# A change to a kernel

A Trainium2 kernel in raw Bass for eight cores. Each change is traced through the code before it is run; then its result is given, and at the end why.

## The inputs

The reference program's inputs, by name, type and shape, before any split over the cores:

~~~text
L0_attn_hidden_states: float32 [2, 4096, 2048]
L0_attn_Wq: float32 [2048, 2048]
L0_attn_Wk: float32 [2048, 512]
L0_attn_Wv: float32 [2048, 512]
L0_attn_Wo: float32 [2048, 2048]
L0_ffn_gate_w: int32 [8192, 2048]
L0_ffn_gate_scale: float32 [8192]
L0_ffn_up_w: int32 [8192, 2048]
L0_ffn_up_scale: float32 [8192]
L0_ffn_down_w: int32 [2048, 8192]
L0_ffn_down_scale: float32 [2048]
~~~

## The kernel

This version passes the check below. Parts that the changes do not touch are left out, as marked.

~~~python
import contextlib
import numpy as np
import ml_dtypes
import concourse.bass as bass
import concourse.mybir as mybir
from concourse.bass_utils import run_bass_kernel_spmd
F32 = mybir.dt.float32
BF16 = mybir.dt.bfloat16
F16 = mybir.dt.float16
I32 = mybir.dt.int32
U16 = mybir.dt.uint16
AF = mybir.ActivationFunctionType
ALU = mybir.AluOpType
AX = mybir.AxisListType
B, S, D = 2, 4096, 2048
HQ, HKV, HD = 16, 4, 128
NCORES = 8
T = 1024
HALO = 512
TK = T + HALO
KC = D // 128
IC = 8192 // 128
NQT = T // 128
EPS = 1e-5
BIG = 1.0e30
HALF = 32
NP = IC // 2
HP = NP // 2
FIN = 12
NIT = HQ * NQT
NPR = 8
LAG = 13
PLAG = 11
NQU = 28
SB0 = 16512
KB = 1024
def build_nc():
    nc = bass.Bass("TRN2", target_bir_lowering=False)
    x_own = nc.dram_tensor("x_own", [KC, 128, T], F32, kind="ExternalInput")
    x_halo = nc.dram_tensor("x_halo", [128, KC * HALO], F32, kind="ExternalInput")
    x_res = nc.dram_tensor("x_res", [NQT, 128, D], F32, kind="ExternalInput")
    masks = nc.dram_tensor("masks", [128, 512], BF16, kind="ExternalInput")
    later = nc.dram_tensor("later", [128, 128], U16, kind="ExternalInput")
    parts = nc.dram_tensor("parts", [128, 1024], BF16, kind="ExternalInput")
    wq_os = nc.dram_tensor("wq_os", [HQ, 128, 2048], F32, kind="ExternalInput")
    wk_os = nc.dram_tensor("wk_os", [HKV, 128, 2048], F32, kind="ExternalInput")
    wv_ks = nc.dram_tensor("wv_ks", [KC, 128, 512], F32, kind="ExternalInput")
    wo_bs = nc.dram_tensor("wo_bs", [4, 128, HQ * 512], F32, kind="ExternalInput")
    wg_is = nc.dram_tensor("wg_is", [IC, 128, 2048], I32, kind="ExternalInput")
    wu_is = nc.dram_tensor("wu_is", [IC, 128, 2048], I32, kind="ExternalInput")
    wd_bs = nc.dram_tensor("wd_bs", [4, 16, 128, 2048], I32, kind="ExternalInput")
    gu_scl = nc.dram_tensor("gu_scl", [128, 128], F32, kind="ExternalInput")
    d_scl = nc.dram_tensor("d_scl", [128, D], F32, kind="ExternalInput")
    ident = nc.dram_tensor("ident", [128, 128], BF16, kind="ExternalInput")
    y1s = nc.dram_tensor("y1s", [NQT, 128, D], F32)
    y_out = nc.dram_tensor("y", [NQT, 128, D], F32, kind="ExternalOutput")
    def at(name, cols, dt, off):
        return nc.alloc_sbuf_tensor_at(name, [128, cols], dt, offset=SB0 + off)
# ... lines 59 to 63 left out
    kT = at("kT", HKV * TK, BF16, 92 * KB)
# ... lines 65 to 67 left out
    msk = at("msk", 512, BF16, 136 * KB)
    prt = at("prt", 1024, BF16, 137 * KB)
    ltr = at("ltr", 128, U16, 139 * KB)
    prb_off = [136 * KB + 6400 + 1280 * i for i in range(6)] + [192 * KB + 512 + 5120 + 1280 * i for i in range(2)]
    prb = [at(f"prb{i}", 512, BF16, prb_off[i]) for i in range(NPR)]
    pT_off = [150 * KB, 155 * KB, 192 * KB + 512]
    pT = [at(f"pT{i}", 5 * 512, BF16, pT_off[i]) for i in range(3)]
    attn = at("attn", HQ * T, BF16, 160 * KB)
# ... lines 76 to 98 left out
    idn = at("idn", 128, BF16, o + 8704)
    mins = [at(f"mins{i}", 1, F32, o + 8960 + 32 * i) for i in range(8)]
# ... lines 101 to 114 left out
    def hcols(c, a, n):
        return ht[c // 4][:, T * (c % 4) + a:T * (c % 4) + a + n]
    with contextlib.ExitStack() as ctx:
        ps = [ctx.enter_context(nc.psum_tensor(f"ps{i}", [128, 1024], F32)) for i in range(4)]
        def bank(b):
            return ps[b // 2][:, 512 * (b % 2):512 * (b % 2) + 512]
        def sem(name):
            return ctx.enter_context(nc.semaphore(name))
# ... lines 123 to 132 left out
        ld_wd = [sem(f"ld_wd{i}") for i in range(4)]
        st_sp = [sem(f"st_sp{i}") for i in range(2)]
        ld_yb = sem("ld_yb")
        st_yb = [sem(f"st_yb{i}") for i in range(2)]
        ld_sy = [sem(f"ld_sy{i}") for i in range(4)]
        ld_wf = [sem(f"ld_wf{i}") for i in range(2)]
        st_y = sem("st_y")
        pe_p, pe_sc, pe_pv, pe_q = sem("pe_p"), sem("pe_sc"), sem("pe_pv"), sem("pe_q")
        pe_wo, pe_m, pe_wd, pe_dt, pe_f = (sem("pe_wo"), sem("pe_m"), sem("pe_wd"), sem("pe_dt"), sem("pe_f"))
        ve_p, ve_min, ve_rec, ve_pv = sem("ve_p"), sem("ve_min"), sem("ve_rec"), sem("ve_pv")
        ve_fold, ve_part = sem("ve_fold"), sem("ve_part")
        po_nm = sem("po_nm")
        ld_pt = [sem(f"ld_pt{i}") for i in range(8)]
        ve_wo, ve_bn, ve_ag, ve_eps, ve_rs, ve_nm, ve_y7 = (sem("ve_wo"), sem("ve_bn"), sem("ve_ag"), sem("ve_eps"),
                                                            sem("ve_rs"), sem("ve_nm"), sem("ve_y7"))
        ve_t3, ve_t2, ve_t4, ve_t1, ve_cw, ve_s = (sem("ve_t3"), sem("ve_t2"), sem("ve_t4"), sem("ve_t1"),
                                                   sem("ve_cw"), sem("ve_s"))
        ve_b, ve_u2, ve_u3, ve_c21, ve_u4, ve_c22, ve_c12 = (sem("ve_b"), sem("ve_u2"), sem("ve_u3"), sem("ve_c21"),
                                                             sem("ve_u4"), sem("ve_c22"), sem("ve_c12"))
        ve_h, ve_cd, ve_dx, ve_da, ve_cf = sem("ve_h"), sem("ve_cd"), sem("ve_dx"), sem("ve_da"), sem("ve_cf")
        ac_p, ac_exp, ac_q, ac_sd, ac_y1, ac_cw, ac_a, ac_sil, ac_yn = (
            sem("ac_p"), sem("ac_exp"), sem("ac_q"), sem("ac_sd"), sem("ac_y1"), sem("ac_cw"), sem("ac_a"),
            sem("ac_sil"), sem("ac_yn"))
        ve_fx, ve_fa, ve_fb, ve_fg, ve_fr, ve_fn, ve_y2 = (
# ... lines 157 to 159 left out
        def qunit(u):
            if u < 4:
                return u, 1
            return 4 + (u - 4) // 8 * 4 + u % 4, (u - 4) // 4 % 2
        Q2, Q3, Q1, Q4 = 0, 2, 4, 6
        def rslot(p, m, r):
            return 4 * (p % 2) + 2 * r + m
        def cslot(p, q, m):
            return (8 * p + q + m) % 12
        def cfree(e, p, k):
            c = 8 * p + k
            if c >= 12:
                q, kk = (c - 12) // 8, (c - 12) % 8
                e.wait_ge(pe_m, 14 * q + (4, 5, 6, 7, 10, 11, 12, 13)[kk] + 1)
            elif k in (2, 3) or c >= 6:
                e.wait_ge(pe_wo, 32)
        def wpos(b, j):
            if (b, j) == (0, 7):
                return 9
            if b == 1 and j < 2:
                return 7 + j
            return 8 * b + j
# ... lines 182 to 184 left out
        WA = 32
        NW = len(slabs)
        @block.tensor
        def _(t):
            def free(b, r):
                if r == 2 or r == 3:
                    t.wait_ge(ve_p, 8 * (r - 1) + b + 1)
                elif b % 2 == 0:
                    t.wait_ge(ve_p, (0, 4, 0, 0, 24)[r] + b // 2 + 1)
                else:
                    t.wait_ge(ac_p, (0, 4, 0, 0, 8)[r] + b // 2 + 1)
            for q in range(2):
                for k in range(8 * q, 8 * q + 8):
                    t.wait_ge(ld_xv[k], 32)
                    for j in range(8):
# ... lines 200 to 203 left out
                        if k == 8 * q + 7:
                            mm.then_inc(pe_p, 1)
                for g in range(HKV):
                    t.wait_ge(ld_wk[q][min(g, 2)], 16 if g < 2 else 32)
                    for tt in range(2):
                        free(2 * g + tt, 2 * q)
                        for k in range(8 * q, 8 * q + 8):
                            mm = t.matmul(bank(2 * g + tt), wk[:, 2048 * g + 128 * k:2048 * g + 128 * k + 128],
                                          xo[:, T * k + 512 * tt:T * k + 512 * tt + 512],
                                          start=(k == 8 * q), stop=(k == 8 * q + 7))
                        mm.then_inc(pe_p, 1)
            for c in range(4):
                t.wait_ge(ld_halo[c // 2], 32)
                for j in range(8):
                    if c == 0:
                        free(j, 3)
                    for k in range(4 * c, 4 * c + 4):
                        xk = xh[:, HALO * k:HALO * k + HALO]
                        if j < 4:
                            mm = t.matmul(bank(j), xk[:, 128 * j:128 * j + 128], wv[:, 512 * k:512 * k + 512],
                                          start=(k == 0), stop=(k == KC - 1))
                        else:
                            mm = t.matmul(bank(j), wk[:, 2048 * (j - 4) + 128 * k:2048 * (j - 4) + 128 * k + 128], xk,
                                          start=(k == 0), stop=(k == KC - 1))
                    if c == 3:
                        mm.then_inc(pe_p, 1)
            for hh in range(4):
                t.wait_ge(ld_wq[hh], 16)
                free(hh, 4)
                for k in range(KC):
                    mm = t.matmul(bank(hh), wq[hh][:, 128 * k:128 * k + 128], xo[:, T * k:T * k + 512],
                                  start=(k == 0), stop=(k == KC - 1))
                mm.then_inc(pe_p, 1)
            def values(m):
                g, qt = m // 8, m % 8
                t.wait_ge(ve_part, 2 * m + 2)
                if m >= 2:
                    t.wait_ge(ve_pv, m - 1)
                for b in range(5):
                    vo = 512 * (qt + b) + 128 * g
                    mm = t.matmul(bank(6 + m % 2), vT[:, vo:vo + 128],
                                  pT[m % 3][:, 512 * b:512 * b + 512], start=(b == 0), stop=(b == 4))
                mm.then_inc(pe_pv, 1)
            def wo_tile(b, j):
                if j == 0 or (b, j) == (1, 2):
                    t.wait_ge(ld_wo[b % 2], (64, 128, 128)[b - 1])
                if b > 1:
                    t.wait_ge(ve_wo, wpos(b - 1, j) + 1)
                elif j < 4:
                    t.wait_ge(ac_exp, NIT)
                elif j < 6:
                    t.wait_ge(ve_wo, wpos(0, j + 2) + 1)
                else:
                    t.wait_ge(ve_pv, 25 + j)
                for h in range(HQ):
                    mm = t.matmul(bank(j), attn[:, T * h + 128 * j:T * h + 128 * j + 128],
                                  wo[b % 2][:, 512 * h:512 * h + 512], start=(h == 0), stop=(h == HQ - 1))
                mm.then_inc(pe_wo, 1)
            t.wait_ge(ld_msk, 64)
            for n in range(NIT + 16):
                if n < NIT:
                    g, qt, hh = n // 32, (n // 4) % 8, n % 4
                    if n < 2:
                        t.wait_ge(ve_p, 29 + n)
                        t.wait_ge(ac_p, 13 + n)
                    if n >= 16 and qt % 4 == 0:
                        t.wait_ge(ac_q, 4 * (n // 16 - 1) + hh + 1)
                    if n >= 2:
                        t.wait_ge(ac_exp, n - 1)
                    ql = qT[g % 2][:, T * hh + 128 * qt:T * hh + 128 * qt + 128]
                    kb = TK * g + 128 * qt
                    sc = ps[n % 2]
                    kl = kT[:, kb:kb + 640].rearrange("p (b q) -> p b q", b=5)
                    t.matmul(sc[:, 256:512].rearrange("p (b q) -> p b q", b=2), ql, kl[:, 0:5:4, :],
                             start=True, stop=(qt >= 4))
                    if qt < 4:
                        t.matmul(sc[:, 256:384], idn[:, :], msk[:, 0:128], start=False, stop=True)
                    mm = t.matmul(sc[:, 512:896], ql, kT[:, kb + 128:kb + 512], start=True, stop=(qt >= 3))
                    if qt < 3:
                        mw = 128 * (3 - qt)
                        mm = t.matmul(sc[:, 512:512 + mw], idn[:, :], msk[:, 128:128 + mw],
                                      start=False, stop=True)
                    mm.then_inc(pe_sc, 1)
                if n >= LAG and n % 4 == LAG % 4 and n - LAG < NIT - 4:
                    values((n - LAG) // 4)
                if n == NIT + 12:
                    wo_tile(1, 0)
                    wo_tile(1, 1)
                    values(NIT // 4 - 1)
                if n < 4 * NQU:
                    u = n // 4
# ... lines 295 to 299 left out
                    for k in range(4 * (n % 4), 4 * (n % 4) + 4):
                        mm = t.matmul(bank(4 + u % 2), wq[h % 12][:, 128 * k:128 * k + 128],
                                      xo[:, T * k + 512 * tt:T * k + 512 * tt + 512],
                                      start=(k == 0), stop=(k == KC - 1))
                    if n % 4 == 3:
                        mm.then_inc(pe_q, 1)
                else:
                    j, part = (n - 4 * NQU) // 4, n % 4
                    if part == 0:
                        t.wait_ge(ld_wo[0], 64)
                        if j < 2:
                            t.wait_ge(ac_q, NQU - 1 + j)
                        else:
                            t.wait_ge(ve_wo, j - 1)
                    if part == 3:
                        t.wait_ge(ve_pv, 25 + j)
                    for h in range(4 * part, 4 * part + 4):
                        mm = t.matmul(bank(4 + j % 2), attn[:, T * h + 128 * j:T * h + 128 * j + 128],
                                      wo[0][:, 512 * h:512 * h + 512], start=(h == 0), stop=(h == HQ - 1))
                    if part == 3:
                        mm.then_inc(pe_wo, 1)
            for b in range(1, 4):
                for j in range(2 if b == 1 else 0, NQT):
                    wo_tile(b, j)
            def empty(p, x):
                if p % HP == 0 and x < 8:
                    if p == 0:
                        t.wait_ge(ve_wo, 24 + x + 1)
                    else:
                        t.wait_ge(ve_dx, 24 + x + 1)
                    return
                q, y = (14 * p + x - 8) // 14, (14 * p + x - 8) % 14
                reader = (ac_a, ve_b, ve_u2, ve_u3, ve_c21, ve_c22, ve_c12)[y // 2]
                t.wait_ge(reader, 2 * q + y % 2 + 1)
            def product(p, x, w, y):
                for k in range(8):
                    mm = t.matmul(bank((14 * p + x) % 8), w[:, 128 * k:128 * k + 128],
                                  y[:, 512 * k:512 * k + 512], start=(k == 0), stop=(k == 7))
                mm.then_inc(pe_m, 1)
            def pair(p):
                for m in range(2):
                    t.wait_ge(ac_cw, 2 * p + m + 1)
                    empty(p, m)
                    if p == 0 and m == 0:
                        for j in range(4):
                            t.wait_ge(ld_tr[j], 16)
# ... lines 346 to 380 left out
            def down(lo, hi, q):
                for d in range(lo, hi):
                    _, b, ss = stages[d]
                    for n, s in enumerate(ss):
# ... lines 385 to 388 left out
                        for j in range(8):
# ... lines 390 to 404 left out
                            if n == len(ss) - 1:
                                mm.then_inc(pe_dt, 1)
                            if n < len(ss) - 1 and j == 7:
                                mm.then_inc(pe_wd, 1)
            for p in range(HP):
                pair(p)
# ... lines 411 to 414 left out
            for j in range(NQT):
                for b in range(4):
# ... lines 417 to 430 left out
                    if (j, b) == (NQT - 1, 3):
                        t.wait_ge(ve_fx, 25)
                        for q in range(2):
                            for c in range(FIN):
                                w = wdf[9 + c // 4][:, 512 * (c % 4) + 256 * q:512 * (c % 4) + 256 * q + 256]
                                mm = t.matmul(bank(7 - 7 * q)[:, 0:256],
                                              hcols(20 + c, 128 * j, 128), w, start=(c == 0), stop=(c == FIN - 1))
                            mm.then_inc(pe_f, 1)
                    else:
                        mm.then_inc(pe_f, 1)
        def slab_read(e, w):
            d, _, _ = slabs[w]
            if w == first_slab[d] + len(stages[d][2]) - 1:
                e.wait_ge(pe_dt, 8 * d + 8)
            else:
                e.wait_ge(pe_wd, w + 1 - d)
        @block.vector
        def _(v):
            def cen2(p, m):
                r = rslot(p, m, 1)
                v.wait_ge(ld_gu[r], 16 * (p // 2 + 1))
                v.tensor_scalar(raw[r][:, :], raw[r][:, :], -128.0, None, ALU.add).then_inc(ve_cw, 1)
            def quarter(p, m, i, k):
                return raw[rslot(p, m, i - 1)][:, 1024 * (k - 1):1024 * k]
            def sum1(p, m):
                v.wait_ge(ve_cw, 2 * p + m + 1)
                cfree(v, p, Q1 + m)
                if p > 0:
                    v.wait_ge(ve_s, 8 * p)
                v.tensor_tensor(cmb[cslot(p, Q1, m)][:, :], quarter(p, m, 2, 1), quarter(p, m, 2, 2),
                                ALU.add).then_inc(ve_s, 1)
            def sum2(p, m):
                v.wait_ge(ac_cw, 2 * p + m + 1)
                v.wait_ge(ve_s, 8 * p + m + 1)
                cfree(v, p, Q2 + m)
                v.tensor_tensor(cmb[cslot(p, Q2, m)][:, :], cmb[cslot(p, Q1, m)][:, :], quarter(p, m, 1, 1),
                                ALU.subtract).then_inc(ve_s, 1)
            def sum3(p, m):
                cfree(v, p, Q3 + m)
                v.tensor_tensor(cmb[cslot(p, Q3, m)][:, :], quarter(p, m, 1, 1), quarter(p, m, 2, 1),
                                ALU.subtract).then_inc(ve_s, 1)
            def sum4(p, m):
                v.wait_ge(ve_s, 8 * p + 2 + m + 1)
                cfree(v, p, Q4 + m)
                v.tensor_tensor(cmb[cslot(p, Q4, m)][:, :], quarter(p, m, 1, 2), cmb[cslot(p, Q2, m)][:, :],
                                ALU.subtract).then_inc(ve_s, 1)
            def cen_wd(w):
                v.wait_ge(ld_wd[w % 4], 16 * (w // 4 + 1))
                v.tensor_scalar(wd[w % 4][:, :], wd[w % 4][:, :], -128.0, None, ALU.add).then_inc(ve_cd, 1)
            def cen_wf(n):
                v.wait_ge(ld_wf[n // 6], 96)
                v.tensor_scalar(wdf[n][:, :], wdf[n][:, :], -128.0, None, ALU.add).then_inc(ve_cf, 1)
            for j in range(0, 8, 2):
                v.wait_ge(pe_p, j + 1)
                v.tensor_copy(pv[j][:, :], bank(j)).then_inc(ve_p, 1)
            for j in range(0, 8, 2):
                v.wait_ge(pe_p, 8 + j + 1)
                v.tensor_copy(pk[j][:, :], bank(j)).then_inc(ve_p, 1)
            for j in range(8):
                v.wait_ge(pe_p, 16 + j + 1)
                if j % 2 == 0:
                    v.wait_ge(ve_p, j // 2 + 1)
                else:
                    v.wait_ge(ac_p, j // 2 + 1)
                v.tensor_tensor(vT[:, 512 * (4 + j):512 * (4 + j) + 512], pv[j][:, :], bank(j),
                                ALU.add).then_inc(ve_p, 1)
            for j in range(8):
                v.wait_ge(pe_p, 24 + j + 1)
                if j % 2 == 0:
                    v.wait_ge(ve_p, 4 + j // 2 + 1)
                else:
                    v.wait_ge(ac_p, 4 + j // 2 + 1)
                a = TK * (j // 2) + HALO + 512 * (j % 2)
                v.tensor_tensor(kT[:, a:a + 512], pk[j][:, :], bank(j), ALU.add).then_inc(ve_p, 1)
            for j in (0, 2):
                v.wait_ge(pe_p, 32 + j + 1)
                v.tensor_copy(vT[:, 512 * j:512 * j + 512], bank(j)).then_inc(ve_p, 1)
            for g in (0, 2):
                v.wait_ge(pe_p, 36 + g + 1)
                v.tensor_copy(kT[:, TK * g:TK * g + HALO], bank(4 + g)).then_inc(ve_p, 1)
            for hh in (0, 2):
                v.wait_ge(pe_p, 40 + hh + 1)
                v.tensor_scalar(qT[0][:, T * hh:T * hh + 512], bank(hh), -1.0 / HD, None,
                                ALU.mult).then_inc(ve_p, 1)
            def attn_out(m):
                g, qt = m // 8, m % 8
                v.wait_ge(pe_pv, m + 1)
                out = attn[:, T * 4 * g:T * 4 * g + 4 * T].rearrange("p (h q) -> p h q", h=4)
                v.tensor_copy(out[:, :, 128 * qt:128 * qt + 128],
                              bank(6 + m % 2).rearrange("p (h q) -> p h q", h=4)).then_inc(ve_pv, 1)
            def add_wo(b, j):
                if b == 0:
                    v.wait_ge(ld_xr0[j], 16)
                else:
                    v.wait_ge(ld_xr[b - 1][j // 4], 64)
                v.wait_ge(pe_wo, wpos(b, j) + 1)
                sl = Sx[j][:, 512 * b:512 * b + 512]
                v.tensor_tensor(sl, sl, bank(j if b > 0 else 4 + j % 2), ALU.add).then_inc(ve_wo, 1)
            def own_keys(m):
                for r in range(4):
                    v.wait_ge(ld_pt[4 * (m % 2) + r], 16 * (m // 2 + 1))
                v.tensor_tensor(pT[m % 3][:, 2048:2560], pT[m % 3][:, 0:512], prt[:, 0:512],
                                ALU.mult).then_inc(ve_part, 1)
            def far_keys(m):
                v.wait_ge(ve_part, 2 * m + 1)
                v.tensor_tensor(pT[m % 3][:, 0:512], pT[m % 3][:, 0:512], prt[:, 512:1024],
                                ALU.mult).then_inc(ve_part, 1)
            v.wait_ge(ld_msk, 64)
            for n in range(NIT + 14):
                if n < NIT:
                    sc = ps[n % 2]
                    v.wait_ge(pe_sc, n + 1)
                    v.copy_predicated(sc[:, 384:512], ltr[:, :], sc[:, 256:384]).then_inc(ve_fold, 1)
                if n >= PLAG and n % 4 == PLAG % 4 and n - PLAG < NIT:
                    own_keys((n - PLAG) // 4)
                if n < NIT:
                    v.wait_ge(ve_fold, n + 1)
                    v.tensor_reduce(mins[n % 8][:, :], sc[:, 384:896], AX.X, ALU.min).then_inc(ve_min, 1)
                if n >= PLAG and n % 4 == PLAG % 4 and n - PLAG < NIT:
                    far_keys((n - PLAG) // 4)
                if 1 <= n < NIT + 1:
                    m = n - 1
                    v.wait_ge(ac_exp, m + 1)
                    v.reciprocal(rec[m % 8][:, :], sums[m % 8][:, :]).then_inc(ve_rec, 1)
                if n > LAG and n % 4 == (LAG + 1) % 4 and n - LAG - 1 < NIT - 4:
                    attn_out((n - LAG - 1) // 4)
                if n >= 117 and n % 4 == 1:
                    add_wo(0, (n - 117) // 4)
            add_wo(1, 0)
            add_wo(1, 1)
            attn_out(NIT // 4 - 1)
            add_wo(0, NQT - 1)
            for j in range(NQT):
                v.wait_ge(ve_wo, wpos(0, j) + 1)
                v.bn_stats(bst[j][:, 0:6], Sx[j][:, 0:512]).then_inc(ve_bn, 1)
            for b in range(1, 3):
                for j in range(NQT):
                    if b > 1 or j > 1:
                        add_wo(b, j)
                    v.wait_ge(ve_wo, wpos(b, j) + 1)
                    v.bn_stats(bst[j][:, 6 * b:6 * b + 6], Sx[j][:, 512 * b:512 * b + 512]).then_inc(ve_bn, 1)
                    if b == 2 and j >= 6:
                        cen2(0, j - 6)
            for m in range(2):
# ... lines 575 to 596 left out
            def tok(buf, j):
                return buf.rearrange("p (k q) -> p k q", k=8)[:, :, 128 * j:128 * j + 128]
            yB11, yB21 = yA[:, 0:4096], yA[:, 4096:8192]
            yB12, yB22 = yC[:, 0:4096], yC[:, 4096:8192]
            def t3_t2(j):
                v.wait_ge(ld_tr[4 + j], 16 if j < 3 else 32)
                v.tensor_tensor(tok(yT3[:, :], j), tok(yB22, j), tok(yB12, j), ALU.subtract).then_inc(ve_t3, 1)
                v.wait_ge(ve_t3, j + 1)
                if j == 0:
                    for i in range(4):
                        v.wait_ge(ld_tr[i], 16)
                v.tensor_tensor(tok(yT2[:, :], j), tok(yT3[:, :], j), tok(yB11, j), ALU.add).then_inc(ve_t2, 1)
            def c11(p, m):
                v.wait_ge(pe_m, 14 * p + 2 + m + 1)
                v.wait_ge(ac_a, 2 * p + m + 1)
                if p > 0:
                    if m == 0:
                        v.wait_ge(ac_sil, 4 * p - 3)
                    else:
                        v.wait_ge(ve_h, 4 * p - 3)
                if p == HP:
                    v.wait_ge(st_yb[0], 256)
                v.tensor_tensor(rb[m][:, :], ra[m][:, :], bank((14 * p + 2 + m) % 8), ALU.add).then_inc(ve_b, 1)
            def u2(p, m):
                v.wait_ge(pe_m, 14 * p + 4 + m + 1)
                v.wait_ge(ve_b, 2 * p + m + 1)
                v.tensor_tensor(ra[m][:, :], ra[m][:, :], bank((14 * p + 4 + m) % 8), ALU.add).then_inc(ve_u2, 1)
            def u3(p, m):
                v.wait_ge(pe_m, 14 * p + 6 + m + 1)
                v.wait_ge(ve_u2, 2 * p + m + 1)
                if p > 0:
                    if m == 0:
                        v.wait_ge(ac_sil, 4 * p - 1)
                    else:
                        v.wait_ge(ve_h, 4 * p - 1)
                if p == HP:
                    v.wait_ge(st_yb[1], 256)
                v.tensor_tensor(rc[m][:, :], ra[m][:, :], bank((14 * p + 6 + m) % 8), ALU.add).then_inc(ve_u3, 1)
            def c21(p, m):
                v.wait_ge(pe_m, 14 * p + 8 + m + 1)
                v.wait_ge(ve_u3, 2 * p + m + 1)
                if p > 0:
                    if m == 0:
                        v.wait_ge(ac_sil, 4 * p - 2)
                    else:
                        v.wait_ge(ve_h, 4 * p - 2)
                v.tensor_tensor(rd[m][:, :], rc[m][:, :], bank((14 * p + 8 + m) % 8),
                                ALU.subtract).then_inc(ve_c21, 1)
            def u4_c22(p, m):
                v.wait_ge(pe_m, 14 * p + 10 + m + 1)
                v.wait_ge(ve_u3, 2 * p + m + 1)
                v.tensor_tensor(ra[m][:, :], ra[m][:, :], bank((14 * p + 10 + m) % 8), ALU.add).then_inc(ve_u4, 1)
                v.wait_ge(ve_c21, 2 * p + m + 1)
                v.tensor_tensor(rc[m][:, :], rc[m][:, :], bank((14 * p + 10 + m) % 8), ALU.add).then_inc(ve_c22, 1)
            def c12(p, m):
                v.wait_ge(pe_m, 14 * p + 12 + m + 1)
                v.wait_ge(ve_u4, 2 * p + m + 1)
                v.tensor_tensor(ra[m][:, :], ra[m][:, :], bank((14 * p + 12 + m) % 8), ALU.add).then_inc(ve_c12, 1)
# ... lines 655 to 751 left out
            def evac(d, j, b):
                v.wait_ge(pe_dt, 8 * d + j + 1)
                if 8 * d + j >= 2:
                    v.wait_ge(ve_da, 8 * d + j - 1)
                v.tensor_tensor(tmp[j % 2][:, :], bank(j), dsc[:, 512 * b:512 * b + 512],
                                ALU.mult).then_inc(ve_dx, 1)
            def accum(d, j, b):
                v.wait_ge(ve_dx, 8 * d + j + 1)
                if d < 4:
                    v.wait_ge(ac_yn, 8 * d + j + 1)
                    sl = ybk[j][:, :]
                else:
                    v.wait_ge(ld_sy[b], 128)
                    sl = Sy[j][:, 512 * b:512 * b + 512]
                v.tensor_tensor(sl, sl, tmp[j % 2][:, :], ALU.add).then_inc(ve_da, 1)
# ... lines 767 to 796 left out
            NF = 4 * NQT
            def stats(n):
                j, b = n // 4, n % 4
                v.wait_ge(po_fa, n + 1)
                dst = bsl if j == NQT - 1 else bst[j]
                v.bn_stats(dst[:, 6 * b:6 * b + 6], Sy[j][:, 512 * b:512 * b + 512]).then_inc(ve_fb, 1)
            def norm(j):
                v.wait_ge(ve_fb, 4 * j + 4 if j < NQT - 1 else 4 * j + 5)
                v.bn_aggr(mv[j][:, :], bst[j][:, :] if j < NQT - 1 else bsl[:, :]).then_inc(ve_fg, 1)
                v.wait_ge(ac_fs, j + 1)
                v.reciprocal(rs[j][:, :], sd[j][:, :]).then_inc(ve_fr, 1)
                v.wait_ge(ve_fr, j + 1)
                v.scalar_tensor_tensor(nm[j][:, :], mv[j][:, 0:1], -1.0, rs[j][:, :], ALU.mult,
                                       ALU.mult).then_inc(ve_fn, 1)
# ... lines 811 to 843 left out
        def _(s):
            for j in range(1, 8, 2):
                s.wait_ge(pe_p, j + 1)
                s.copy(pv[j][:, :], bank(j)).then_inc(ac_p, 1)
            for j in range(1, 8, 2):
                s.wait_ge(pe_p, 8 + j + 1)
                s.copy(pk[j][:, :], bank(j)).then_inc(ac_p, 1)
            for j in (1, 3):
                s.wait_ge(pe_p, 32 + j + 1)
                s.copy(vT[:, 512 * j:512 * j + 512], bank(j)).then_inc(ac_p, 1)
            for g in (1, 3):
                s.wait_ge(pe_p, 36 + g + 1)
                s.copy(kT[:, TK * g:TK * g + HALO], bank(4 + g)).then_inc(ac_p, 1)
            for hh in (1, 3):
                s.wait_ge(pe_p, 40 + hh + 1)
                s.activation(qT[0][:, T * hh:T * hh + 512], bank(hh), AF.Copy, bias=0.0,
                             scale=-1.0 / HD).then_inc(ac_p, 1)
            for n in range(NIT):
                if n >= 4 and n % 4 == 0 and n <= 4 * NQU:
                    u = n // 4 - 1
                    h, tt = qunit(u)
                    s.wait_ge(pe_q, u + 1)
                    s.activation(qT[(h // 4) % 2][:, T * (h % 4) + 512 * tt:T * (h % 4) + 512 * tt + 512],
                                 bank(4 + u % 2), AF.Copy, bias=0.0, scale=-1.0 / HD).then_inc(ac_q, 1)
                s.wait_ge(ve_min, n + 1)
                if n >= NPR:
                    s.wait_ge(ld_pt[n % 8], 16 * (n // 8))
                s.activation(prb[n % NPR][:, :], ps[n % 2][:, 384:896], AF.Exp, bias=mins[n % 8][:, :],
                             scale=-1.0, accum_out=sums[n % 8][:, :]).then_inc(ac_exp, 1)
            def spill(j):
                s.dma_start(y1s[j, :, :], Sx[j][:, :]).then_inc(st_sp[min(j // 2, 1)], 16)
            def cen1(p, m):
                r = rslot(p, m, 0)
                s.wait_ge(ld_gu[r], 16 * (p // 2 + 1))
                s.activation(raw[r][:, :], raw[r][:, :], AF.Copy, bias=-128.0, scale=1.0).then_inc(ac_cw, 1)
            def spill_block(j, b):
                s.dma_start(y1s[j, :, 512 * b:512 * b + 512], Sx[j][:, 512 * b:512 * b + 512]).then_inc(st_sp[0], 16)
            for b in range(3):
                s.wait_ge(ve_wo, wpos(b, 0) + 1)
# ... lines 883 to 886 left out
            for n in range(NQT):
                s.wait_ge(ve_ag, n + 1)
                s.activation(sd[n][:, :], mv[n][:, 1:2], AF.Sqrt, bias=eps[:, :]).then_inc(ac_sd, 1)
                if n == 0:
                    spill_block(0, 3)
# ... lines 892 to 894 left out
                e = D if n < NQT - 1 else 1024
                s.activation(y1b[n][:, 0:e], Sx[n][:, 0:e], AF.Identity, bias=nm1[n][:, :],
                             scale=rs1[n][:, :]).then_inc(ac_y1, 1)
            s.wait_ge(ld_scl, 16)
            def copy_a(p, m):
                s.wait_ge(pe_m, 14 * p + m + 1)
                if p > 0:
                    if m == 0:
                        s.wait_ge(ac_sil, 4 * p)
                    else:
                        s.wait_ge(ve_h, 4 * p)
                if p == HP:
                    s.wait_ge(st_yb[0], 256)
                s.copy(ra[m][:, :], bank((14 * p + m) % 8)).then_inc(ac_a, 1)
            def sil_of(p, x):
                i = 2 * p + (0, 1, 1, 0)[x]
                s.wait_ge((ve_b, ve_c21, ve_c22, ve_c12)[x], 2 * p + 1)
                src = (rb, rd, rc, ra)[x][0][:, :]
                if 4 * p + x >= 2:
                    s.wait_ge(ve_h, 4 * p + x - 1)
                if p == HP and x == 0:
                    s.wait_ge(ve_da, 32)
                s.activation(sil[x % 2][:, :], src, AF.Silu, bias=0.0, scale=gus[:, i:i + 1]).then_inc(ac_sil, 1)
            def spair(p):
                copy_a(p, 0)
# ... lines 920 to 946 left out
            for j in range(NQT):
                s.wait_ge(ve_fg, j + 1)
                s.activation(sd[j][:, :], mv[j][:, 1:2], AF.Sqrt, bias=eps[:, :]).then_inc(ac_fs, 1)
                s.wait_ge(ve_fn, j + 1)
                for a, e in ((0, 1024), (1024, 2048)) if j < NQT - 1 else ((1536, 2048),):
                    yl = Sy[j][:, a:e]
                    s.activation(yl, yl, AF.Identity, bias=nm[j][:, :], scale=rs[j][:, :]).then_inc(ac_y2, 1)
                    if j == NQT - 1:
                        s.wait_ge(ac_y2, 2 * j + 1)
                        s.dma_start(y_out[j, :, a:e], yl).then_inc(st_y, 16)
        @block.gpsimd
        def _(g):
            for q in range(2):
# ... lines 960 to 962 left out
                for i in range(HKV):
                    a = 1024 * q
                    g.dma_start(wk[:, 2048 * i + a:2048 * i + a + 1024],
                                wk_os[i, :, a:a + 1024]).then_inc(ld_wk[q][min(i, 2)], 16)
            for i in range(4):
                g.dma_start(xh[:, 4 * HALO * i:4 * HALO * i + 4 * HALO],
# ... lines 969 to 974 left out
            def xr(b, j):
                g.dma_start(Sx[j][:, 512 * b:512 * b + 512],
                            x_res[j, :, 512 * b:512 * b + 512]).then_inc(ld_xr0[j] if b == 0 else ld_xr[b - 1][j // 4], 16)
            for n in range(NIT):
                g.wait_ge(ve_rec, n + 1)
                g.tensor_scalar(prb[n % NPR][:, :], prb[n % NPR][:, :], rec[n % 8][:, :], 1.0, ALU.mult,
                                ALU.mult).then_inc(po_nm, 1)
# ... lines 982 to 1001 left out
            def gu(p, x):
                src = wg_is if x % 2 == 0 else wu_is
                r = 4 * (p % 2) + x
                g.dma_start(raw[r][:, :], src[2 * p + x // 2, :, :]).then_inc(ld_gu[r], 16)
            g.wait_ge(pe_pv, 32)
            for i in range(8):
                g.wait_ge(ld_pt[i], 256)
            for b in range(2, 4):
                g.wait_ge(pe_wo, (10, 16)[b - 2])
# ... lines 1011 to 1023 left out
            def first_free(p):
                g.wait_ge(pe_m, 14 * p + 4)
                g.wait_ge(ve_s, 8 * p + 8)
            def second_free(p):
                g.wait_ge(pe_m, 14 * p + 10)
            def wds(w):
                if w >= 4:
                    slab_read(g, w - 4)
                _, b, sl = slabs[w]
                g.dma_start(wd[w % 4][:, :], wd_bs[b, sl, :, :]).then_inc(ld_wd[w % 4], 16)
# ... lines 1034 to 1056 left out
            def wfs(n):
                g.dma_start(wdf[n][:, :], wd_bs[n // 3, 13 + n % 3, :, :]).then_inc(ld_wf[n // 6], 16)
# ... lines 1059 to 1083 left out
        def _(sy):
            sy.wait_ge(ld_xv[KC - 1], 32)
            sy.dma_start(msk[:, :], masks[:, :]).then_inc(ld_msk, 16)
            sy.dma_start(idn[:, :], ident[:, :]).then_inc(ld_msk, 16)
            sy.dma_start(ltr[:, :], later[:, :]).then_inc(ld_msk, 16)
            sy.dma_start(prt[:, :], parts[:, :]).then_inc(ld_msk, 16)
            for n in range(NIT):
                m = n // 4
                sy.wait_ge(po_nm, n + 1)
                if m >= 3:
                    sy.wait_ge(pe_pv, m - 2)
                out = pT[m % 3][:, :].rearrange("p (b h q) -> p b h q", b=5, h=4)
                sy.dma_start_transpose(out[:, 0:4, n % 4, :], prb[n % NPR][:, :]).then_inc(ld_pt[n % 8], 16)
            sy.wait_ge(pe_pv, 32)
            for i in range(8):
                sy.wait_ge(ld_pt[i], 256)
            sy.dma_start(gus[:, :], gu_scl[:, :]).then_inc(ld_scl, 16)
            for j in range(NQT - 1):
                dst = (yA if j < 4 else yC)[:, :].rearrange("p (k q) -> p k q", k=KC)
                sy.wait_ge(ac_y1, j + 1)
                sy.dma_start_transpose(dst[:, :, 128 * (j % 4):128 * (j % 4) + 128], y1b[j][:, :]).then_inc(ld_tr[j], 16)
            dst = yC[:, :].rearrange("p (k q) -> p k q", k=KC)
# ... lines 1106 to 1143 left out
def _prep_shared(inp):
# ... lines 1145 to 1154 left out
    def oslab(W, oc):
        return np.ascontiguousarray(W.reshape(KC, 128, oc, 128).transpose(2, 1, 0, 3).reshape(oc, 128, KC * 128))
    def islab(W):
        return np.ascontiguousarray(W.reshape(IC, 128, KC, 128).transpose(0, 3, 2, 1).reshape(IC, 128, KC * 128))
# ... lines 1159 to 1165 left out
    parts = np.tile(np.stack([later.T == 0, later.T == 1])[:, :, None, :], (1, 1, 4, 1))
# ... lines 1167 to 1170 left out
def _mk_masks(part):
    return np.full((128, 512), BIG if part == 0 else 0.0, np.float32).astype(ml_dtypes.bfloat16)
def _prep_core(x, c):
    b, part = c // 4, c % 4
    tok0 = T * part
    xb = np.asarray(x)[b]
    x_res = np.ascontiguousarray(xb[tok0:tok0 + T].reshape(NQT, 128, D))
    x_own = np.ascontiguousarray(xb[tok0:tok0 + T].T.reshape(KC, 128, T))
    halo = np.zeros((HALO, D), np.float32)
    if part:
        halo[:] = xb[tok0 - HALO:tok0]
    x_halo = np.ascontiguousarray(halo.T.reshape(KC, 128, HALO).transpose(1, 0, 2).reshape(128, KC * HALO))
    return dict(x_own=x_own, x_res=x_res, x_halo=x_halo, masks=_mk_masks(part))
# ... lines 1184 to 1199 left out
~~~

## The check

Each version is built for the chip and then run in the instruction-level simulator with its race detector on. The run must end, and the outputs must be finite and agree with the reference within bounds. A version can fail by a data race, a semaphore race, a deadlock, NaN or inf, wrong values, a read of memory that it has not written, or a refusal by the build. The simulator fills memory that was never written with NaN and refuses most reads of bytes that still belong to an earlier tile.

## Change 1, to the kernel above

~~~diff
--- before.py
+++ after.py
@@ -139,7 +139,7 @@
         st_y = sem("st_y")
         pe_p, pe_sc, pe_pv, pe_q = sem("pe_p"), sem("pe_sc"), sem("pe_pv"), sem("pe_q")
         pe_wo, pe_m, pe_wd, pe_dt, pe_f = (sem("pe_wo"), sem("pe_m"), sem("pe_wd"), sem("pe_dt"), sem("pe_f"))
-        ve_p, ve_min, ve_rec, ve_pv = sem("ve_p"), sem("ve_min"), sem("ve_rec"), sem("ve_pv")
+        ve_p, ve_min, ve_rec, ac_pv = sem("ve_p"), sem("ve_min"), sem("ve_rec"), sem("ac_pv")
         ve_fold, ve_part = sem("ve_fold"), sem("ve_part")
         po_nm = sem("po_nm")
         ld_pt = [sem(f"ld_pt{i}") for i in range(8)]
@@ -238,7 +238,7 @@
                 g, qt = m // 8, m % 8
                 t.wait_ge(ve_part, 2 * m + 2)
                 if m >= 2:
-                    t.wait_ge(ve_pv, m - 1)
+                    t.wait_ge(ac_pv, m - 1)
                 for b in range(5):
                     vo = 512 * (qt + b) + 128 * g
                     mm = t.matmul(bank(6 + m % 2), vT[:, vo:vo + 128],
@@ -254,7 +254,7 @@
                 elif j < 6:
                     t.wait_ge(ve_wo, wpos(0, j + 2) + 1)
                 else:
-                    t.wait_ge(ve_pv, 25 + j)
+                    t.wait_ge(ac_pv, 25 + j)
                 for h in range(HQ):
                     mm = t.matmul(bank(j), attn[:, T * h + 128 * j:T * h + 128 * j + 128],
                                   wo[b % 2][:, 512 * h:512 * h + 512], start=(h == 0), stop=(h == HQ - 1))
@@ -263,26 +263,25 @@
             for n in range(NIT + 16):
                 if n < NIT:
                     g, qt, hh = n // 32, (n // 4) % 8, n % 4
-                    if n < 2:
-                        t.wait_ge(ve_p, 29 + n)
-                        t.wait_ge(ac_p, 13 + n)
+                    if n == 0:
+                        t.wait_ge(ve_p, 29)
+                        t.wait_ge(ac_p, 14)
+                    if n == 2:
+                        t.wait_ge(ve_p, 30)
                     if n >= 16 and qt % 4 == 0:
                         t.wait_ge(ac_q, 4 * (n // 16 - 1) + hh + 1)
-                    if n >= 2:
-                        t.wait_ge(ac_exp, n - 1)
+                    if n >= 3:
+                        t.wait_ge(ac_exp, n - 2)
                     ql = qT[g % 2][:, T * hh + 128 * qt:T * hh + 128 * qt + 128]
                     kb = TK * g + 128 * qt
-                    sc = ps[n % 2]
-                    kl = kT[:, kb:kb + 640].rearrange("p (b q) -> p b q", b=5)
-                    t.matmul(sc[:, 256:512].rearrange("p (b q) -> p b q", b=2), ql, kl[:, 0:5:4, :],
-                             start=True, stop=(qt >= 4))
+                    sc, far = bank(n % 3), bank(3)[:, 128 * (n % 3):128 * (n % 3) + 128]
+                    t.matmul(far, ql, kT[:, kb:kb + 128], start=True, stop=(qt >= 4))
                     if qt < 4:
-                        t.matmul(sc[:, 256:384], idn[:, :], msk[:, 0:128], start=False, stop=True)
-                    mm = t.matmul(sc[:, 512:896], ql, kT[:, kb + 128:kb + 512], start=True, stop=(qt >= 3))
+                        t.matmul(far, idn[:, :], msk[:, 0:128], start=False, stop=True)
+                    mm = t.matmul(sc, ql, kT[:, kb + 128:kb + 640], start=True, stop=(qt >= 3))
                     if qt < 3:
                         mw = 128 * (3 - qt)
-                        mm = t.matmul(sc[:, 512:512 + mw], idn[:, :], msk[:, 128:128 + mw],
-                                      start=False, stop=True)
+                        mm = t.matmul(sc[:, 0:mw], idn[:, :], msk[:, 128:128 + mw], start=False, stop=True)
                     mm.then_inc(pe_sc, 1)
                 if n >= LAG and n % 4 == LAG % 4 and n - LAG < NIT - 4:
                     values((n - LAG) // 4)
@@ -312,7 +311,7 @@
                         else:
                             t.wait_ge(ve_wo, j - 1)
                     if part == 3:
-                        t.wait_ge(ve_pv, 25 + j)
+                        t.wait_ge(ac_pv, 25 + j)
                     for h in range(4 * part, 4 * part + 4):
                         mm = t.matmul(bank(4 + j % 2), attn[:, T * h + 128 * j:T * h + 128 * j + 128],
                                       wo[0][:, 512 * h:512 * h + 512], start=(h == 0), stop=(h == HQ - 1))
@@ -512,12 +511,6 @@
                 v.wait_ge(pe_p, 40 + hh + 1)
                 v.tensor_scalar(qT[0][:, T * hh:T * hh + 512], bank(hh), -1.0 / HD, None,
                                 ALU.mult).then_inc(ve_p, 1)
-            def attn_out(m):
-                g, qt = m // 8, m % 8
-                v.wait_ge(pe_pv, m + 1)
-                out = attn[:, T * 4 * g:T * 4 * g + 4 * T].rearrange("p (h q) -> p h q", h=4)
-                v.tensor_copy(out[:, :, 128 * qt:128 * qt + 128],
-                              bank(6 + m % 2).rearrange("p (h q) -> p h q", h=4)).then_inc(ve_pv, 1)
             def add_wo(b, j):
                 if b == 0:
                     v.wait_ge(ld_xr0[j], 16)
@@ -526,39 +519,38 @@
                 v.wait_ge(pe_wo, wpos(b, j) + 1)
                 sl = Sx[j][:, 512 * b:512 * b + 512]
                 v.tensor_tensor(sl, sl, bank(j if b > 0 else 4 + j % 2), ALU.add).then_inc(ve_wo, 1)
-            def own_keys(m):
+            def far_keys(m):
                 for r in range(4):
                     v.wait_ge(ld_pt[4 * (m % 2) + r], 16 * (m // 2 + 1))
-                v.tensor_tensor(pT[m % 3][:, 2048:2560], pT[m % 3][:, 0:512], prt[:, 0:512],
+                if m >= 3:
+                    v.wait_ge(pe_pv, m - 2)
+                v.tensor_tensor(pT[m % 3][:, 0:512], pT[m % 3][:, 2048:2560], prt[:, 512:1024],
                                 ALU.mult).then_inc(ve_part, 1)
-            def far_keys(m):
+            def own_keys(m):
                 v.wait_ge(ve_part, 2 * m + 1)
-                v.tensor_tensor(pT[m % 3][:, 0:512], pT[m % 3][:, 0:512], prt[:, 512:1024],
+                v.tensor_tensor(pT[m % 3][:, 2048:2560], pT[m % 3][:, 2048:2560], prt[:, 0:512],
                                 ALU.mult).then_inc(ve_part, 1)
             v.wait_ge(ld_msk, 64)
             for n in range(NIT + 14):
                 if n < NIT:
-                    sc = ps[n % 2]
+                    sc, far = bank(n % 3), bank(3)[:, 128 * (n % 3):128 * (n % 3) + 128]
                     v.wait_ge(pe_sc, n + 1)
-                    v.copy_predicated(sc[:, 384:512], ltr[:, :], sc[:, 256:384]).then_inc(ve_fold, 1)
+                    v.copy_predicated(sc[:, 384:512], ltr[:, :], far).then_inc(ve_fold, 1)
+                if n >= PLAG and n % 4 == PLAG % 4 and n - PLAG < NIT:
+                    far_keys((n - PLAG) // 4)
+                if n < NIT:
+                    v.wait_ge(ve_fold, n + 1)
+                    v.tensor_reduce(mins[n % 8][:, :], sc, AX.X, ALU.min).then_inc(ve_min, 1)
                 if n >= PLAG and n % 4 == PLAG % 4 and n - PLAG < NIT:
                     own_keys((n - PLAG) // 4)
-                if n < NIT:
-                    v.wait_ge(ve_fold, n + 1)
-                    v.tensor_reduce(mins[n % 8][:, :], sc[:, 384:896], AX.X, ALU.min).then_inc(ve_min, 1)
-                if n >= PLAG and n % 4 == PLAG % 4 and n - PLAG < NIT:
-                    far_keys((n - PLAG) // 4)
-                if 1 <= n < NIT + 1:
-                    m = n - 1
+                if 2 <= n < NIT + 2:
+                    m = n - 2
                     v.wait_ge(ac_exp, m + 1)
                     v.reciprocal(rec[m % 8][:, :], sums[m % 8][:, :]).then_inc(ve_rec, 1)
-                if n > LAG and n % 4 == (LAG + 1) % 4 and n - LAG - 1 < NIT - 4:
-                    attn_out((n - LAG - 1) // 4)
                 if n >= 117 and n % 4 == 1:
                     add_wo(0, (n - 117) // 4)
             add_wo(1, 0)
             add_wo(1, 1)
-            attn_out(NIT // 4 - 1)
             add_wo(0, NQT - 1)
             for j in range(NQT):
                 v.wait_ge(ve_wo, wpos(0, j) + 1)
@@ -858,7 +850,17 @@
                 s.wait_ge(pe_p, 40 + hh + 1)
                 s.activation(qT[0][:, T * hh:T * hh + 512], bank(hh), AF.Copy, bias=0.0,
                              scale=-1.0 / HD).then_inc(ac_p, 1)
-            for n in range(NIT):
+            def attn_out(m):
+                g, qt = m // 8, m % 8
+                s.wait_ge(pe_pv, m + 1)
+                out = attn[:, T * 4 * g:T * 4 * g + 4 * T].rearrange("p (h q) -> p h q", h=4)
+                s.copy(out[:, :, 128 * qt:128 * qt + 128],
+                       bank(6 + m % 2).rearrange("p (h q) -> p h q", h=4)).then_inc(ac_pv, 1)
+            for n in range(NIT + 14):
+                if n > LAG and n % 4 == (LAG + 1) % 4 and n - LAG - 1 < NIT - 4:
+                    attn_out((n - LAG - 1) // 4)
+                if n >= NIT:
+                    continue
                 if n >= 4 and n % 4 == 0 and n <= 4 * NQU:
                     u = n // 4 - 1
                     h, tt = qunit(u)
@@ -868,8 +870,9 @@
                 s.wait_ge(ve_min, n + 1)
                 if n >= NPR:
                     s.wait_ge(ld_pt[n % 8], 16 * (n // 8))
-                s.activation(prb[n % NPR][:, :], ps[n % 2][:, 384:896], AF.Exp, bias=mins[n % 8][:, :],
+                s.activation(prb[n % NPR][:, :], bank(n % 3), AF.Exp, bias=mins[n % 8][:, :],
                              scale=-1.0, accum_out=sums[n % 8][:, :]).then_inc(ac_exp, 1)
+            attn_out(NIT // 4 - 1)
             def spill(j):
                 s.dma_start(y1s[j, :, :], Sx[j][:, :]).then_inc(st_sp[min(j // 2, 1)], 16)
             def cen1(p, m):
@@ -1093,7 +1096,7 @@
                 if m >= 3:
                     sy.wait_ge(pe_pv, m - 2)
                 out = pT[m % 3][:, :].rearrange("p (b h q) -> p b h q", b=5, h=4)
-                sy.dma_start_transpose(out[:, 0:4, n % 4, :], prb[n % NPR][:, :]).then_inc(ld_pt[n % 8], 16)
+                sy.dma_start_transpose(out[:, 1:5, n % 4, :], prb[n % NPR][:, :]).then_inc(ld_pt[n % 8], 16)
             sy.wait_ge(pe_pv, 32)
             for i in range(8):
                 sy.wait_ge(ld_pt[i], 256)
~~~

### Trace

1. The diff in order.
   - Semaphores: `ve_pv` becomes `ac_pv`. `values`, `wo_tile` and part 3 of the first wo block wait on the new name.
   - PE score loop: the score moves to `bank(n % 3)`, one product over key blocks 1 to 4. The block-0 product goes to 128 columns of `bank(3)`. The waits become `ve_p` 29 and `ac_p` 14 at n=0, `ve_p` 30 at n=2, and `ac_exp` n-2 from n=3.
   - Vector: `attn_out` is removed. `far_keys` now runs first and reads 2048:2560, and `own_keys` works in place. The fold reads `far`, the minimum covers a whole bank, and the reciprocal lags two trips.
   - Scalar: `attn_out` is added, the loop grows to NIT+14, and the exponential reads `bank(n % 3)`.
   - Sync: the transposes write blocks 1:5 of `pT`.

2. Renamed semaphore. `ac_pv` is incremented once per `attn_out`, 31 times in the Scalar loop (n=14, 18, ..., 134) and once after it, so 32 in all. The last wait is `t.wait_ge(ac_pv, 25 + j)` with j=7, which is 32. The counts agree. Any use of the old name in left-out lines cannot be seen.

3. Start-up waits. Vector increments of `ve_p` number 4+4+8+8+2+2=28 before the queries, so 29 is head 0 out of bank 0 and 30 is head 2 out of bank 2. Scalar's `ac_p` is 4+4+2+2=12 before them, so 13 is bank 1 and 14 is bank 3. Trip 0 writes banks 0 and 3 after 29 and 14. Trip 1 writes bank 1, already covered by 14. Trip 2 writes bank 2 after 30. The first-use waits cover the banks and also `qT[0]`.

4. Are the score columns still what later stages expect? `kT[:, kb + 128:kb + 640]` gives blocks 1, 2, 3, 4 at columns 0, 128, 256, 384. The fold writes `sc[:, 384:512]`, block 4, from block 0 under `ltr`. Masks at qt=0 cover `sc[:, 0:384]`, blocks 1 to 3, as before. The transpose puts these into `pT` blocks 1 to 4, with the folded block at 2048:2560. `far_keys` makes block 0 from it with `prt[:, 512:1024]`. `own_keys` then waits for `ve_part` 2m+1 and multiplies in place by `prt[:, 0:512]`. `vT` index `qt + b` matches all five blocks. Values are unchanged.

5. Is block 0 of `pT[m % 3]` overwritten while PE still reads it? Transposes no longer touch it, and `far_keys` gained `v.wait_ge(pe_pv, m - 2)`. At m=3 that is 1, the end of `values(0)`, the last reader of slot 0. Closed.

6. Operands. The score is 512 fp32 columns, one bank. The fold has one PSUM data input, an SBUF mask and a PSUM output. Scalar's `attn_out` reads one PSUM bank and writes SBUF. All are legal. In bank 3, each far product with `start=True` clears bits for the whole bank, but its mask product follows on PE before the next far product starts, so no accumulation is cut.

7. Can the new Scalar waits close a cycle? Scalar trip 14 waits for `pe_pv` 1, from `values(0)` after score 13. Score 13 needs `ac_exp` 11, and `values(0)` needs `ve_part` 2 from Vector trip 11, whose transposes need the reciprocal of score 3, made on trip 5. All of that lies before Scalar trip 14. In the middle, `values(m)` on PE trip 4m+13 needs `attn_out(m-2)`, Scalar trip 4m+6. At the end, part 3 of j=7 on trip 143 needs `attn_out(31)`, which follows `values(31)` on trip 140. `add_wo(0, 5)`, on Vector trip 137, meets `ve_wo` 6 for trip 140. No cycle appears in the printed lines.

8. Is a score bank rewritten before its readers end? Trip n=3 rewrites bank 0 after `ac_exp` 1, which is the exponential of score 0. That waited on `ve_min` 1, after the minimum and the fold. At n=50 the wait is 48, so score 47 is finished, and 47 % 3 = 50 % 3. The same chain covers the 128 bytes-disjoint columns of `far` in slot n % 3. Score banks 0 to 2 are ordered, and so are the far columns taken alone.

9. What of bank 3 as a whole? It holds three far slots, all on 128 partitions: columns 0:128, 128:256, 256:384. The slots are disjoint, but the Trainium skill (PSUM) says two engines on the same bank and quadrant at once collide, disjoint columns included, and that the guard must go by bank and not by address. The far columns' ordering in step 8 is therefore not sufficient.

   First trips: `mm.then_inc(pe_sc, 1)` for n=0 releases Vector's `v.copy_predicated(sc[:, 384:512], ltr[:, :], far)`, which reads bank 3 columns 0:128. PE goes on to its first share of the query product in bank 4, then to n=1. At n=1 the printed code has no wait before `t.matmul(far, ql, kT[:, kb:kb + 128], ...)`, which writes bank 3 columns 128:256. At n=2 the only wait is `ve_p` 30, incremented before the folds.

10. Does some other wait happen to order it? At n=50 PE has waited for `ac_exp` 48, so folds up to 47 are done, while folds 48 and 49 may still be reading bank 3. `values` waits on `ve_part`: on trip 13 this is 2, reached during Vector trip 11, which leaves folds 12 and 13 open before score 14. `ac_q` increments come from Scalar and wait on no later fold. No printed wait on PE names `ve_fold`. Lines 295 to 299 are left out and hold the query product's waits; nothing shown makes them a guard on the folds. The previous layout had pairs of banks per score with `ac_exp` n-1, so the earlier fold of a pair had always ended before PE wrote there. That separation is lost.

    So a TensorE write and a VectorE read of bank 3 are unordered from n=1 on nearly every trip.

11. Remaining places. `wo_tile(1, j)` for j<4 waits `ac_exp` NIT, which ends every reader of banks 0 to 3. Tiles 6 and 7 wait `ac_pv` 31 and 32. `mins` and `sums` have eight slots against a lag of two or three. These hold.

12. Weighing: data flow, counts and slots hold, and no deadlock is seen. The one fault is bank 3, shared by PE's next far product and Vector's fold of the previous score with no wait between them. It is met at n=1 and is a PSUM bank conflict. The forecast is a data race. The doubt left is whether the detector judges by bank at disjoint columns.

Verdict before the run: it fails with a data race (chance of passing: 14 in 100).

### Result

The version failed with a data race.

~~~text
PsumBankConflict: PSUM bank conflict (core 0): DVE READ(ps1) and the earlier PE WRITE(ps1) both use PSUM bank 3, partitions 0-31, and nothing orders them: the earlier instruction is PE instruction #466 and engine DVE is only synchronized with PE instructions through #452.
Prior Instruction I-819 :  PE Matmult out=[dt.float32@ps1_set+768:[[1024, 128], [1, 128]]] in=[dt.bfloat16@msk_63_set:[[512, 128], [1, 128]], dt.bfloat16@idn_187_set:[[128, 128], [1, 128]]] start_tensor_calc=False stop_tensor_calc=True tile_size=(128, 128) tile_position=(0, 0) 
Current Instruction I-9352 : DVE CopyPredicated out=[dt.float32@ps0_set+384:[[1024, 128], [1, 128]]] in=[dt.uint16@ltr_65_set:[[128, 128], [1, 128]], dt.float32@ps1_set+512:[[1024, 128], [1, 128]]]  update:S[ve_fold]++1
~~~

## Trying a fix

Steps 9 and 10 found this. Vector's fold of score 0 reads `ps1` from 512, bank 3 columns 0:128; PE #466, the `ps1+768` mask product of n=2, is already issued. Vector knows PE only through #452. Each far product needs a wait for the preceding `ve_fold`.

~~~diff
--- before.py
+++ after.py
@@ -273,4 +273,6 @@
                     if n >= 3:
                         t.wait_ge(ac_exp, n - 2)
+                    if n >= 1:
+                        t.wait_ge(ve_fold, n)
                     ql = qT[g % 2][:, T * hh + 128 * qt:T * hh + 128 * qt + 128]
                     kb = TK * g + 128 * qt
~~~

Fold n-1 now ends before PE writes bank 3 for score n, and `pe_sc` already holds fold n behind that write. Both directions are ordered, whichever columns are used. The new risk is a deadlock: fold n-1 needs `pe_sc` n and Vector trip n-2, whose key, reciprocal and wo waits rest on earlier PE trips, so none is seen. A second fault in the left-out lines or in the moved `attn_out` remains possible. Chance of passing: 88 in 100.

The patched version passed the check.

The run confirms the cause at this check; the patched version was not run on a chip. The patch cures the fault and keeps the three score banks. The wait also holds back the score product into `bank(n % 3)`, which did not need it, so its overlap with fold n-1 is given up. The printed code shows no other place to mend.

## Why change 1 failed

The deciding rule, from the message and the PSUM page of the Trainium skill, is that engines are separated by bank and quadrant, disjoint columns included. Before the change, `ps[n % 2]` with `ac_exp` n-1 meant that the last fold of a bank pair had ended before PE wrote there again. By the same page, overlapping accesses also harm a chip: PSUM_COLLISION and wrong reads (not run).

The trace in hindsight. Step 9 decided it, setting aside step 8's column-by-column ordering because the guard must go by bank; step 10 found no other PE wait that orders the folds. The message pairs fold 0 with the mask product of n=2; the n=1 write of step 9 comes earlier on PE and is just as unordered against fold 0. The result settles the doubt about disjoint columns, and for the reported pair that the left-out query-product lines of step 10 hold no guard. Step 2 also rested on left-out lines for the old name. The patched version passes with `ve_fold` as the one added wait, which agrees with step 7: no cycle stood behind the conflict.

To carry over. When a change packs rotating PSUM slots into one bank to deepen a pipeline, check that each access, read or write, is ordered after every earlier access by another engine to the same bank and quadrant, on any slot.
